# Split high/low float32r products for the late column panels, with split buffers laid over finished row-sum storage

A Trainium2 kernel in raw Bass, reviewed for correctness before it was run.

## The reference

~~~python
import numpy as np
import jax
import jax.numpy as jnp
def _softmax(x, axis=-1):
    return jax.nn.softmax(x, axis=axis)
def _gelu(x):
    return jax.nn.gelu(x, approximate=True)
def _silu(x):
    return jax.nn.silu(x)
def _sigmoid(x):
    return jax.nn.sigmoid(x)
def _layernorm(x, axis=-1, eps=1e-05):
    m = jnp.mean(x, axis=axis, keepdims=True)
    v = jnp.var(x, axis=axis, keepdims=True)
    return (x - m) / jnp.sqrt(v + eps)
def _scatter_add(tgt, idx, src, axis=0):
    return tgt.at[idx].add(src)
def _segment_sum(src, seg, n):
    return jax.ops.segment_sum(src, seg, n)
kernel_name = 'mk_adj_resnorm_d1_adj_r2_fc2b85'
def setup_inputs(seed: int=0):
    np.random.seed(seed)
    _w = jnp.asarray
    def _rec_inputs():
        import jax
        import jax.numpy as jnp
        _gk = jax.random.key(seed)
        x = -0.000929 + 1 * jax.random.normal(jax.random.fold_in(_gk, 1), (8192, 128), jnp.float32)
        _a = jax.random.bernoulli(jax.random.fold_in(_gk, 2), 0.000488281, (8192, 8192))
        _a = jnp.logical_or(_a, jnp.eye(8192, dtype=bool))
        _af = _a.astype(jnp.float32)
        _af = _af * jax.random.uniform(jax.random.fold_in(_gk, 3), (8192, 8192), jnp.float32, 0.05, 1)
        adj = _af
        return (x, adj)
    x, adj = _rec_inputs()
    def _L0_gnn_setup():
        import jax, jax.numpy as jnp
        import numpy as np
        N, D = (4096, 128)
        key = jax.random.key(seed)
        k1, k2 = jax.random.split(key)
        h = jax.random.normal(k1, (N, D), dtype=jnp.float32)
        adj = jax.random.uniform(k2, (N, N), dtype=jnp.float32)
        I = jnp.eye(N, dtype=jnp.float32)
        lambda_ = jnp.array(1.0, dtype=jnp.float32)
        return {'h': h, 'adj': adj, 'I': I, 'lambda_': lambda_}
    _L0_gnn_all = _L0_gnn_setup()
    _L0_gnn_in = {k: v for k, v in _L0_gnn_all.items() if k in ('lambda_',)}
    del _L0_gnn_all
    return {'x': x, 'adj': adj, 'L0_gnn_lambda_': _L0_gnn_in['lambda_']}
def reference(x, adj, L0_gnn_lambda_):
    import jax
    import jax.numpy as jnp
    def _L0_gnn_ref(h, adj, I, lambda_):
        import jax, jax.numpy as jnp
        import numpy as np
        N, D = (4096, 128)
        lambda_max = 1.0 + jax.nn.relu(lambda_)
        alpha = (2.0 * lambda_max - 2.0) / lambda_max
        beta = 2.0 / lambda_max
        Ak = alpha * I + beta * adj
        row_sum = Ak.sum(axis=1)
        d_inv_sqrt = jnp.power(row_sum, -0.5)
        d_inv_sqrt = jnp.where(jnp.isinf(d_inv_sqrt), 0.0, d_inv_sqrt)
        A = d_inv_sqrt[:, None] * Ak * d_inv_sqrt[None, :]
        return A @ h
    eye = jnp.eye(8192, dtype=adj.dtype)
    x = _layernorm(x + _L0_gnn_ref(x, adj, eye, L0_gnn_lambda_), axis=-1)
    return x
_drawn_inputs = setup_inputs
def setup_inputs(seed=0):
    import zlib
    import numpy as np
    out = dict(_drawn_inputs(seed))
    spreads = {}
    factors = {}
    for name, (base, spread) in spreads.items():
        noise = np.random.default_rng([zlib.crc32(name.encode()), seed]).standard_normal(out[name].shape)
        drawn = base * np.exp(spread * noise) if base else spread * noise
        out[name] = jnp.asarray(drawn.astype(out[name].dtype))
    for name, factor in factors.items():
        out[name] = (out[name] * factor).astype(out[name].dtype)
    return out
~~~

## The kernel before

This version passed the check below.

~~~python
from contextlib import ExitStack
import concourse.bass as bass
from concourse import mybir
ALU = mybir.AluOpType
ACT = mybir.ActivationFunctionType
AX = mybir.AxisListType
F32 = mybir.dt.float32
P = 128
K = 4
W = P * K
D = 128
EPS = 1e-5
BAND = 3
RING = 6
LANES = 4
BANKS = 4
TURN_LAG = 2
HELD_LAG = 3
ROW_AT = 1
BEFORE_ROW = 2
MIXED = 4
SUMS = 2
def gnn_resnorm(nc, x, adj, lam, out):
    N = x.shape[0]
    NP = N // W
    LAST = NP - 1
    adj_rows = adj.rearrange("c r p f -> (c r p) f")
    x_rows = x.rearrange("(r p k) d -> (r p) (k d)", p=P, k=K)
    out_rows = out.rearrange("(r p k) d -> (r p) (k d)", p=P, k=K)
    class Step:
        def __init__(self, t, before):
            self.t = t
            self.held = [r for r in range(t - BAND, t + 1) if r >= 0] if t >= 0 else []
            self.pairs = max(0, LAST - (t + 1 + BAND))
            self.tail = LAST - t - self.pairs
            self.again = max(0, t - BAND)
            self.width = 2 if t >= 0 else 1
            if before is None:
                self.ring0 = self.prod0 = self.sum0 = 0
            else:
                self.ring0, self.prod0, self.sum0 = before.ends
            w, cols = self.width, self.width - 1
            self.between = min(self.pairs, len(self.held))
            front = len(self.held) - self.between
            self.held_prod = [self.prod0 + j + max(0, j - front + 1) for j in range(len(self.held))]
            self.ring_tail = self.ring0 + w * self.pairs
            self.ring_again = self.ring_tail + cols * self.tail
            self.lag = HELD_LAG if t >= 0 else 1
            self.early = min(self.tail, max(0, self.pairs - self.lag))
            self.row_early = t >= 0 and self.early == self.tail
            self.prod_pairs = self.prod0 + len(self.held)
            self.prod_tail = self.prod_pairs + cols * self.pairs
            self.prod_again = self.prod_tail + cols * self.tail
            self.sum_tail = self.sum0 + w * self.pairs + self.early
            self.sum_end = self.sum_tail + w * self.tail - self.early
            self.ends = (self.ring_again + self.again, self.prod_again + self.again, self.sum_end)
            self.after_row = self.again - min(BEFORE_ROW, self.again)
        def pair_sum(self, s, base):
            return self.sum0 + self.width * s + min(self.early, max(0, base - self.lag))
        def tail_sum(self, s):
            return self.sum_tail + (self.width - 1) * s + max(0, s - self.early)
    steps = []
    for t in range(-1, NP):
        steps.append(Step(t, steps[-1] if steps else None))
    final = steps[-1]
    def repeat(eng, count, unroll, body, first=0, apart=0):
        apart = min(apart, count)
        for s in range(first, first + apart):
            body(s, s, 0)
        first, count = first + apart, count - apart
        full = count // unroll
        if full >= 2:
            with eng.Fori(0, full) as i:
                for j in range(unroll):
                    body(i * unroll + (first + j), first + j, i)
        else:
            full = 0
        for s in range(first + full * unroll, first + count):
            body(s, s, 0)
    with ExitStack() as ctx:
        def sb(name, shape):
            return ctx.enter_context(nc.sbuf_tensor(name, shape, F32))
        def ps(name, shape):
            return ctx.enter_context(nc.psum_tensor(name, shape, F32))
        def sem(name):
            return ctx.enter_context(nc.semaphore(name))
        acc = sb("acc", [P, NP * W])
        part = sb("part", [P, NP * W])
        ring = sb("ring", [P, RING * K * W])
        held = sb("held", [P, (BAND + 1) * (BAND + 2) // 2 * K * W])
        block_sum = sb("block_sum", [P, SUMS * W])
        xin = sb("xin", [P, 2, W])
        y = sb("y", [P, 2, W])
        ones = sb("ones", [P, 1])
        neg_half = sb("neg_half", [P, K])
        ident = sb("ident", [P, P])
        lam_sb = sb("lam_sb", [P, 1])
        coef = sb("coef", [P, 8])
        alpha, beta = coef[:, 4:5], coef[:, 3:4]
        rs = sb("rs", [P, 5, K])
        d_all = sb("d_all", [P, NP * K])
        d_sq = sb("d_sq", [P, NP * K])
        own = sb("own", [P, NP * K])
        nbr = sb("nbr", [P, NP * K])
        stats = sb("stats", [P, 2, K, 6])
        mv = sb("mv", [P, 2, K, 2])
        rstd = sb("rstd", [P, 2, K])
        var_eps = sb("var_eps", [P, 2, K])
        shift = sb("shift", [P, 2, K])
        nmean = sb("nmean", [P, 2, K])
        prod = ps("prod", [P, BANKS * 512])
        row_ps = ps("row_ps", [P, 512])
        turned = ps("turned", [P, 2, 512])
        lane = [sem(f"ring_lane{j}") for j in range(LANES)]
        held_loaded = [sem(f"held_loaded{d}") for d in range(BAND + 1)]
        ring_free = sem("ring_free")
        summed = sem("summed")
        part_added = sem("part_added")
        multiplied = sem("multiplied")
        gathered = sem("gathered")
        row_summed = sem("row_summed")
        pow_asked = sem("pow_asked")
        pow_done = sem("pow_done")
        y_ready = sem("y_ready")
        x_loaded = [sem(f"x_loaded{j}") for j in range(2)]
        lam_loaded = sem("lam_loaded")
        pool_set = sem("pool_set")
        ident_set = sem("ident_set")
        dve_chain = sem("dve_chain")
        pool_chain = sem("pool_chain")
        scales_ready = sem("scales_ready")
        xe_loaded = [sem(f"xe_loaded{j}") for j in range(2)]
        transposed = sem("transposed")
        nbr_scaled = sem("nbr_scaled")
        own_scaled = sem("own_scaled")
        stats_done = sem("stats_done")
        norm_ready = sem("norm_ready")
        normed = sem("normed")
        stored = [sem(f"stored{j}") for j in range(2)]
        def slot(q):
            return ring[:, bass.ds((q % RING) * (K * W), K * W)]
        def held_slot(r, c):
            d = c - r
            s = d * (d + 1) // 2 + c % (d + 1)
            return held[:, s * K * W:(s + 1) * K * W]
        def adj_block(c, r):
            return adj_rows[bass.ds((c * NP + r) * P, P), :]
        def bank(m):
            return prod[:, bass.ds((m % BANKS) * 512, 512)]
        def sum_buf(e):
            return block_sum[:, bass.ds((e % SUMS) * W, W)]
        def panel(t, r):
            return t[:, bass.ds(r * W, W)]
        def wait_load(eng, base, per, unroll, i, extra=0):
            value = base // LANES + 1 + extra + i * (per * unroll // LANES)
            if not isinstance(value, int) or value > 0:
                eng.wait_ge(lane[base % LANES], value * 16)
        def wait_held(eng, r, c):
            eng.wait_ge(held_loaded[c - r], (r + 1) * 16)
        def pair_unroll(w):
            return LANES // w
        def epilogue_rows():
            return final.held + list(range(final.again))
        def result(e):
            return out_buf[:, (e % 2) * W:(e % 2 + 1) * W]
        out_buf = held[:, 0:2 * W]
        own_x = held[:, 2 * W:4 * W]
        mixed = held[:, 4 * W:(4 + MIXED) * W]
        block = ctx.enter_context(nc.Block())
        @block.sync
        def _(sp):
            sp.dma_start(lam_sb[:, :], lam[0:1, 0:1].to_broadcast([P, 1])).then_inc(lam_loaded, 16)
            def load(q, qbase, src, per, unroll, i):
                if qbase >= RING:
                    sp.wait_ge(ring_free, q - (RING - 1))
                wait_load(sp, qbase, per, unroll, i, extra=-1)
                sp.dma_start(slot(q), src).then_inc(lane[qbase % LANES], 16)
            for st in steps:
                t, w = st.t, st.width
                u = pair_unroll(w)
                def pair(s, base, i):
                    q, qb = st.ring0 + w * s, st.ring0 + w * base
                    load(q, qb, adj_block(LAST - s, t + 1), w, u, i)
                    if t >= 0:
                        load(q + 1, qb + 1, adj_block(t, s + (t + 1)), w, u, i)
                repeat(sp, st.pairs, u, pair, apart=RING if t < 0 else 0)
                if t >= 0:
                    for s in range(st.tail):
                        load(st.ring_tail + s, st.ring_tail + s, adj_block(t, t + 1 + st.pairs + s), 0, 0, 0)
                def again(s, base, i):
                    load(st.ring_again + s, st.ring_again + base, adj_block(t, s), 1, LANES, i)
                repeat(sp, st.again, LANES, again)
        @block.tensor
        def _(pe):
            def product(rhs, m, mbase, t):
                if mbase >= BANKS:
                    pe.wait_ge(gathered, m - (BANKS - 1))
                for k in range(K):
                    mm = pe.matmul(bank(m), y[:, t % 2, k * D:(k + 1) * D], rhs[:, k * W:(k + 1) * W],
                                   start=(k == 0), stop=(k == K - 1))
                mm.then_inc(multiplied, 1)
            def row_sums(r, sums):
                pe.wait_ge(part_added, sums)
                for k in range(K):
                    mm = pe.matmul(row_ps[:, k:k + 1], part[:, r * W + k:(r + 1) * W:K], ones[:, :],
                                   start=True, stop=True)
                mm.then_inc(row_summed, 1)
            def turn(e):
                r = epilogue_rows()[e]
                pe.wait_ge(gathered, final.prod0 + e + 1)
                if e == 0:
                    pe.wait_ge(ident_set, 1)
                if e >= 2:
                    pe.wait_ge(nbr_scaled, e - 1)
                for k in range(K):
                    mm = pe.transpose(turned[:, e % 2, k * P:(k + 1) * P],
                                      acc[:, r * W + k:(r + 1) * W:K], ident[:, :])
                mm.then_inc(transposed, 1)
            pe.wait_ge(pool_set, 1)
            for st in steps:
                t, w = st.t, st.width
                u = pair_unroll(w)
                if t >= 0:
                    pe.wait_ge(y_ready, t + 1)
                    def pair(s, base, i, m0=st.prod_pairs):
                        wait_load(pe, st.ring0 + w * base + 1, w, u, i)
                        product(slot(st.ring0 + 1 + w * s), m0 + s, m0 + base, t)
                    front = len(st.held) - st.between
                    for j, r in enumerate(st.held):
                        if j >= front:
                            pair(j - front, j - front, 0, m0=st.prod0 + j)
                        product(held_slot(r, t), st.held_prod[j], st.held_prod[j], t)
                    repeat(pe, st.pairs - st.between, u, pair, first=st.between,
                           apart=BANKS - 2 if t == 0 else 0)
                    for s in range(st.tail):
                        if st.row_early and s == ROW_AT:
                            row_sums(t + 1, st.sum_tail)
                        wait_load(pe, st.ring_tail + s, 0, 0, 0)
                        product(slot(st.ring_tail + s), st.prod_tail + s, st.prod_tail + s, t)
                if t == LAST:
                    break
                def again(s, base, i):
                    wait_load(pe, st.ring_again + base, 1, LANES, i)
                    product(slot(st.ring_again + s), st.prod_again + s, st.prod_again + base, t)
                repeat(pe, st.again - st.after_row, LANES, again)
                if not st.row_early:
                    row_sums(t + 1, st.sum_end)
                repeat(pe, st.after_row, LANES, again, first=st.again - st.after_row)
            for e in range(NP + TURN_LAG):
                if len(final.held) <= e < NP:
                    s = e - len(final.held)
                    wait_load(pe, final.ring_again + s, 0, 0, 0)
                    product(slot(final.ring_again + s), final.prod0 + e, final.prod0 + e, LAST)
                if e >= len(final.held):
                    for f in range(e - TURN_LAG if e > len(final.held) else 0, e - TURN_LAG + 1):
                        turn(f)
        @block.vector
        def _(dve):
            link_count = [0]
            def link(ins):
                link_count[0] += 1
                ins.then_inc(dve_chain, 1)
                dve.wait_ge(dve_chain, link_count[0])
            link(nc.vector.memset(ones[:, :], 1.0))
            dve.wait_ge(lam_loaded, 16)
            link(nc.vector.tensor_scalar(coef[:, 0:1], lam_sb[:, :], 0.0, 1.0, ALU.max, ALU.add))
            link(nc.vector.reciprocal(coef[:, 1:2], coef[:, 0:1]))
            link(nc.vector.tensor_scalar(coef[:, 2:3], coef[:, 0:1], 2.0, -2.0, ALU.mult, ALU.add))
            link(nc.vector.tensor_scalar(beta, coef[:, 1:2], 2.0, None, ALU.mult))
            link(nc.vector.tensor_tensor(alpha, coef[:, 2:3], coef[:, 1:2], ALU.mult))
            dve.wait_ge(pool_set, 1)
            def block_sums(src, e, ebase, done=None):
                if ebase >= SUMS:
                    dve.wait_ge(part_added, e - (SUMS - 1))
                nc.vector.tensor_reduce(sum_buf(e), src.rearrange("p (k i) -> p i k", k=K), AX.X,
                                        ALU.add).then_inc(summed, 1)
            def free_slots(sums, count):
                dve.wait_ge(summed, sums)
                dve.sem_inc(ring_free, count)
            def gather(m, r):
                nc.vector.tensor_tensor(panel(acc, r), panel(acc, r), bank(m), ALU.add).then_inc(gathered, 1)
            def scale_x(r):
                dve.wait_ge(row_summed, r + 1)
                link(nc.vector.tensor_scalar(rs[:, 0, :], row_ps[:, 0:K], beta, alpha, ALU.mult, ALU.add))
                link(nc.vector.tensor_scalar(rs[:, 1, :], rs[:, 0, :], 0.0, None, ALU.is_equal))
                nc.vector.tensor_tensor(rs[:, 2, :], rs[:, 0, :], rs[:, 1, :], ALU.add).then_inc(pow_asked, 1)
                link(nc.vector.tensor_scalar(rs[:, 3, :], rs[:, 1, :], -1.0, 1.0, ALU.mult, ALU.add))
                dve.wait_ge(pow_done, r + 1)
                d = d_all[:, r * K:(r + 1) * K]
                link(nc.vector.tensor_tensor(d, rs[:, 4, :], rs[:, 3, :], ALU.mult))
                dve.wait_ge(x_loaded[r % 2], 16 * (r // 2 + 1))
                nc.vector.tensor_tensor(y[:, r % 2, :].rearrange("p (k d) -> p k d", k=K),
                                        xin[:, r % 2, :].rearrange("p (k d) -> p k d", k=K),
                                        d.unsqueeze(2).to_broadcast([P, K, D]), ALU.mult).then_inc(y_ready, 1)
            for st in steps[:-1]:
                t, w = st.t, st.width
                u = pair_unroll(w)
                def pair(s, base, i, m0=st.prod_pairs):
                    q, e = st.ring0 + w * s, st.pair_sum(s, base)
                    qb, eb = st.ring0 + w * base, st.pair_sum(base, base)
                    wait_load(dve, qb, w, u, i)
                    block_sums(slot(q), e, eb)
                    if t >= 0:
                        wait_load(dve, qb + 1, w, u, i)
                        block_sums(slot(q + 1), e + 1, eb + 1)
                        dve.wait_ge(multiplied, m0 + s + 1)
                        free_slots(e + 2, 2)
                        gather(m0 + s, s + (t + 1))
                    else:
                        free_slots(e + 1, 1)
                    if 0 <= base - st.lag < st.early:
                        row_held(base - st.lag, e + w)
                def row_held(j, e):
                    c = LAST - st.pairs - j
                    wait_held(dve, t + 1, c)
                    block_sums(held_slot(t + 1, c), e, e)
                front = len(st.held) - st.between
                for j, r in enumerate(st.held):
                    if j >= front:
                        pair(j - front, j - front, 0, m0=st.prod0 + j)
                    dve.wait_ge(multiplied, st.held_prod[j] + 1)
                    gather(st.held_prod[j], r)
                repeat(dve, st.pairs - st.between, u, pair, first=st.between,
                       apart=max(0, st.lag + st.early - st.between))
                for s in range(st.tail):
                    q, e = st.ring_tail + s, st.tail_sum(s)
                    if s >= st.early:
                        row_held(s, e)
                        e += 1
                    if t >= 0:
                        wait_load(dve, q, 0, 0, 0)
                        block_sums(slot(q), e, e)
                        dve.wait_ge(multiplied, st.prod_tail + s + 1)
                        free_slots(e + 1, 1)
                        gather(st.prod_tail + s, t + 1 + st.pairs + s)
                    if st.row_early and s == ROW_AT:
                        scale_x(t + 1)
                def again(s, base, i):
                    dve.wait_ge(multiplied, st.prod_again + s + 1)
                    dve.sem_inc(ring_free, 1)
                    gather(st.prod_again + s, s)
                repeat(dve, st.again - st.after_row, LANES, again)
                if not st.row_early:
                    scale_x(t + 1)
                repeat(dve, st.after_row, LANES, again, first=st.again - st.after_row)
            dve.wait_ge(y_ready, NP)
            nc.vector.tensor_scalar(nbr[:, :], d_all[:, :], beta, None, ALU.mult)
            link(nc.vector.tensor_tensor(d_sq[:, :], d_all[:, :], d_all[:, :], ALU.mult))
            nc.vector.tensor_scalar(own[:, :], d_sq[:, :], alpha, 1.0, ALU.mult, ALU.add).then_inc(scales_ready, 1)
            def panel_stats(e):
                b = e % 2
                dve.wait_ge(nbr_scaled, e + 1)
                dve.wait_ge(own_scaled, e + 1)
                if e >= 2:
                    dve.wait_ge(norm_ready, e - 1)
                m = mixed[:, e % MIXED * W:(e % MIXED + 1) * W]
                link(nc.vector.tensor_tensor(m, m, own_x[:, b * W:(b + 1) * W], ALU.add))
                for k in range(K):
                    ins = nc.vector.bn_stats(stats[:, b, k, :], m[:, k * D:(k + 1) * D])
                link(ins)
                for k in range(K):
                    ins = nc.vector.bn_aggr(mv[:, b, k, :], stats[:, b, k, :])
                ins.then_inc(stats_done, 1)
            lag = TURN_LAG + 1
            for e in range(NP + lag):
                if e < NP:
                    dve.wait_ge(multiplied, final.prod0 + e + 1)
                    if e >= len(final.held):
                        dve.sem_inc(ring_free, 1)
                    gather(final.prod0 + e, epilogue_rows()[e])
                if e >= lag:
                    panel_stats(e - lag)
        @block.gpsimd
        def _(pool):
            link_count = [0]
            def link(ins):
                link_count[0] += 1
                ins.then_inc(pool_chain, 1)
                pool.wait_ge(pool_chain, link_count[0])
            nc.gpsimd.memset(part[:, :], 0.0)
            nc.gpsimd.memset(neg_half[:, :], -0.5)
            link(nc.gpsimd.memset(ident[:, :], 0.0))
            nc.gpsimd.affine_select(out=ident[:, :], in_=ident[:, :], compare_op=ALU.not_equal, fill=1.0,
                                    base=0, pattern=[[-1, P]], channel_multiplier=1).then_inc(ident_set, 1)
            nc.gpsimd.memset(acc[:, :], 0.0).then_inc(pool_set, 1)
            pool.wait_ge(pool_set, 1)
            def add_sums(e, ebase, r):
                pool.wait_ge(summed, e + 1)
                if ebase >= 1:
                    pool.wait_ge(part_added, e)
                nc.gpsimd.tensor_tensor(panel(part, r), panel(part, r), sum_buf(e),
                                        ALU.add).then_inc(part_added, 1)
            for st in steps[:-1]:
                t, w = st.t, st.width
                def pair(s, base, i):
                    e, eb = st.pair_sum(s, base), st.pair_sum(base, base)
                    add_sums(e, eb, t + 1)
                    if t >= 0:
                        add_sums(e + 1, eb + 1, s + (t + 1))
                    if 0 <= base - st.lag < st.early:
                        add_sums(e + w, eb + w, t + 1)
                def power():
                    pool.wait_ge(pow_asked, t + 2)
                    nc.gpsimd.tensor_tensor(rs[:, 4, :], rs[:, 2, :], neg_half[:, :],
                                            ALU.pow).then_inc(pow_done, 1)
                repeat(pool, st.pairs, 2, pair, apart=min(st.pairs, st.lag + st.early))
                for s in range(st.tail):
                    e = st.tail_sum(s)
                    if s >= st.early:
                        add_sums(e, e, t + 1)
                        e += 1
                    if t >= 0:
                        add_sums(e, e, t + 1 + st.pairs + s)
                    if st.row_early and s == ROW_AT:
                        power()
                if not st.row_early:
                    power()
            def norm_scales(e):
                b = e % 2
                pool.wait_ge(stats_done, e + 1)
                if e >= 2:
                    pool.wait_ge(normed, e - 1)
                nc.gpsimd.tensor_scalar(nmean[:, b, :], mv[:, b, :, 0], -1.0, None, ALU.mult)
                link(nc.gpsimd.tensor_scalar(var_eps[:, b, :], mv[:, b, :, 1], EPS, None, ALU.add))
                link(nc.gpsimd.tensor_tensor(rstd[:, b, :], var_eps[:, b, :], neg_half[:, :], ALU.pow))
                nc.gpsimd.tensor_tensor(shift[:, b, :], nmean[:, b, :], rstd[:, b, :],
                                        ALU.mult).then_inc(norm_ready, 1)
            pool.wait_ge(scales_ready, 1)
            pool.wait_ge(multiplied, final.prod_pairs)
            for e in range(NP + 1):
                if e < NP:
                    r, b = epilogue_rows()[e], e % 2
                    pool.wait_ge(xe_loaded[b], 16 * (e // 2 + 1))
                    if e >= 2:
                        pool.wait_ge(stats_done, e - 1)
                    nc.gpsimd.tensor_tensor(
                        own_x[:, b * W:(b + 1) * W].rearrange("p (k d) -> p k d", k=K),
                        xin[:, b, :].rearrange("p (k d) -> p k d", k=K),
                        own[:, r * K:(r + 1) * K].unsqueeze(2).to_broadcast([P, K, D]),
                        ALU.mult).then_inc(own_scaled, 1)
                if e >= 1:
                    norm_scales(e - 1)
        @block.scalar
        def _(act):
            for st in steps[:-1]:
                t, r = st.t, st.t + 1
                for s in range(st.tail):
                    c = LAST - st.pairs - s
                    d = c - r
                    if t >= d:
                        act.wait_ge(multiplied, st.held_prod[st.held.index(t - d)] + 1)
                    if r >= 1:
                        wait_held(act, r - 1, r - 1 + d)
                    act.dma_start(held_slot(r, c), adj_block(c, r)).then_inc(held_loaded[d], 16)
                if r >= 2:
                    act.wait_ge(y_ready, r - 1)
                act.dma_start(xin[:, r % 2, :], x_rows[r * P:(r + 1) * P, :]).then_inc(x_loaded[r % 2], 16)
            def load_x(e):
                r = epilogue_rows()[e]
                if e >= 2:
                    act.wait_ge(own_scaled, e - 1)
                act.dma_start(xin[:, e % 2, :], x_rows[r * P:(r + 1) * P, :]).then_inc(xe_loaded[e % 2], 16)
            act.wait_ge(scales_ready, 1)
            load_x(0)
            act.wait_ge(multiplied, final.prod_pairs)
            for e in range(NP + 2):
                if e + 1 < NP:
                    load_x(e + 1)
                if e < NP:
                    r, b = epilogue_rows()[e], e % 2
                    act.wait_ge(transposed, e + 1)
                    m0 = e % MIXED * W
                    if e >= MIXED:
                        act.wait_ge(stats_done, e - MIXED + 1)
                    for k in range(K):
                        ins = nc.scalar.activation(mixed[:, m0 + k * D:m0 + (k + 1) * D],
                                                   turned[:, b, k * P:(k + 1) * P], ACT.Copy,
                                                   scale=nbr[:, r * K + k:r * K + k + 1])
                    ins.then_inc(nbr_scaled, 1)
                if e >= 2:
                    f, b = e - 2, e % 2
                    m0 = f % MIXED * W
                    act.wait_ge(norm_ready, f + 1)
                    if f >= 2:
                        act.wait_ge(stored[b], 16 * (f // 2))
                    for k in range(K):
                        ins = nc.scalar.activation(result(f)[:, k * D:(k + 1) * D],
                                                   mixed[:, m0 + k * D:m0 + (k + 1) * D], ACT.Identity,
                                                   bias=shift[:, b, k:k + 1], scale=rstd[:, b, k:k + 1])
                    ins.then_inc(normed, 1)
                    r = epilogue_rows()[f]
                    act.wait_ge(normed, f + 1)
                    act.dma_start(out_rows[r * P:(r + 1) * P, :], result(f)).then_inc(stored[b], 16)
            for j in range(2):
                act.wait_ge(stored[j], 16 * (NP // 2))
def kernel(x, adj, L0_gnn_lambda_):
    import numpy as np
    import concourse.bacc as bacc
    from concourse.bass_utils import run_bass_kernel_spmd
    x, adj, lam = np.asarray(x), np.asarray(adj), np.asarray(L0_gnn_lambda_)
    NP = x.shape[0] // W
    blocks = adj.reshape(NP, W, NP, P, K).transpose(2, 0, 3, 4, 1).reshape(NP, NP, P, K * W)
    arrays = {"x_dram": np.ascontiguousarray(x), "adj_dram": np.ascontiguousarray(blocks),
              "lam_dram": np.ascontiguousarray(lam.reshape(1, 1))}
    nc = bacc.Bacc("TRN2", target_bir_lowering=False, num_devices=1)
    args = [nc.dram_tensor(n, a.shape, mybir.dt.from_np(a.dtype), kind="ExternalInput").ap()
            for n, a in arrays.items()]
    out = nc.dram_tensor("out_dram", x.shape, F32, kind="ExternalOutput").ap()
    gnn_resnorm(nc, *args, out)
    r = run_bass_kernel_spmd(nc, [arrays], core_ids=[0])
    return r.results[0]["out_dram"]
~~~

## The change

For the column panels from `first_split` up to the one before last, three of the four fp32 matmul slices per block become three float32r matmuls each: high by high, high by low, and low by high. ScalarE rounds each adjacency slice into `hi`, while VectorE and GpSimd share the residual `lo`, one item ahead of TensorE. The scaled features are likewise split into `y_hi` and `y_lo`. SBUF is nearly full, so the new buffers reuse the space of `part` panels whose row sums are already finished, and the held-block loads are interleaved with ScalarE's new work.

~~~diff
--- before.py
+++ after.py
@@ -4,8 +4,9 @@
 ALU = mybir.AluOpType
 ACT = mybir.ActivationFunctionType
 AX = mybir.AxisListType
 F32 = mybir.dt.float32
+F32R = mybir.dt.float32r
 P = 128
 K = 4
 W = P * K
 D = 128
@@ -17,8 +18,11 @@
 TURN_LAG = 2
 HELD_LAG = 3
 ROW_AT = 1
 BEFORE_ROW = 2
+SLICES = 3
+HELD_AFTER = 2
+SPLIT_BUFS = 4
 MIXED = 4
 SUMS = 2
 def gnn_resnorm(nc, x, adj, lam, out):
     N = x.shape[0]
@@ -84,9 +88,8 @@
             return ctx.enter_context(nc.psum_tensor(name, shape, F32))
         def sem(name):
             return ctx.enter_context(nc.semaphore(name))
         acc = sb("acc", [P, NP * W])
-        part = sb("part", [P, NP * W])
         ring = sb("ring", [P, RING * K * W])
         held = sb("held", [P, (BAND + 1) * (BAND + 2) // 2 * K * W])
         block_sum = sb("block_sum", [P, SUMS * W])
         xin = sb("xin", [P, 2, W])
@@ -107,14 +110,27 @@
         rstd = sb("rstd", [P, 2, K])
         var_eps = sb("var_eps", [P, 2, K])
         shift = sb("shift", [P, 2, K])
         nmean = sb("nmean", [P, 2, K])
+        with ExitStack() as early:
+            part = early.enter_context(nc.sbuf_tensor("part", [P, NP * W], F32))
+        def sb_r(name, shape):
+            return ctx.enter_context(nc.sbuf_tensor(name, shape, F32R))
+        hi = sb_r("hi", [P, SPLIT_BUFS, W])
+        lo = sb_r("lo", [P, SPLIT_BUFS, W])
+        y_hi = sb_r("y_hi", [P, 2, W])
+        y_lo = sb_r("y_lo", [P, 2, W])
+        first_split = 2 * SPLIT_BUFS + 4 - 1
         prod = ps("prod", [P, BANKS * 512])
         row_ps = ps("row_ps", [P, 512])
         turned = ps("turned", [P, 2, 512])
         lane = [sem(f"ring_lane{j}") for j in range(LANES)]
         held_loaded = [sem(f"held_loaded{d}") for d in range(BAND + 1)]
         ring_free = sem("ring_free")
+        hi_ready = sem("hi_ready")
+        lo_by_dve = sem("lo_by_dve")
+        lo_by_pool = sem("lo_by_pool")
+        slices_used = sem("slices_used")
         summed = sem("summed")
         part_added = sem("part_added")
         multiplied = sem("multiplied")
         gathered = sem("gathered")
@@ -156,8 +172,41 @@
             if not isinstance(value, int) or value > 0:
                 eng.wait_ge(lane[base % LANES], value * 16)
         def wait_held(eng, r, c):
             eng.wait_ge(held_loaded[c - r], (r + 1) * 16)
+        def is_split(st):
+            return first_split <= st.t < LAST
+        class Item:
+            def __init__(self, st, j):
+                self.st, self.j, self.m = st, j, st.prod0 + j
+                nh = len(st.held)
+                self.tail = j - nh if nh <= j < nh + st.tail else None
+                self.again = j - nh - st.tail if j >= nh + st.tail else None
+                if j < nh:
+                    self.row, self.src = st.held[j], held_slot(st.held[j], st.t)
+                elif self.tail is not None:
+                    self.row, self.q = st.t + 1 + self.tail, st.ring_tail + self.tail
+                else:
+                    self.row, self.q = self.again, st.ring_again + self.again
+                if j >= nh:
+                    self.src = slot(self.q)
+                self.slice0 = SLICES * (self.m - split_items[0].m if split_items else 0)
+            def wait(self, eng):
+                if self.j >= len(self.st.held):
+                    wait_load(eng, self.q, 0, 0, 0)
+                else:
+                    wait_held(eng, self.row, self.st.t)
+        split_items = []
+        for st in steps:
+            if is_split(st):
+                assert st.pairs == 0
+                for j in range(NP):
+                    split_items.append(Item(st, j))
+        def step_items(st):
+            return [x for x in split_items if x.st is st]
+        def next_item(x):
+            n = x.m - split_items[0].m + 1
+            return split_items[n] if n < len(split_items) else None
         def pair_unroll(w):
             return LANES // w
         def epilogue_rows():
             return final.held + list(range(final.again))
@@ -215,12 +264,39 @@
                 for k in range(K):
                     mm = pe.transpose(turned[:, e % 2, k * P:(k + 1) * P],
                                       acc[:, r * W + k:(r + 1) * W:K], ident[:, :])
                 mm.then_inc(transposed, 1)
+            def split_product(x):
+                p, t = x.st.t % 2, x.st.t
+                pe.wait_ge(gathered, x.m - (BANKS - 1))
+                for k in range(SLICES):
+                    n = x.slice0 + k
+                    b = n % SPLIT_BUFS
+                    if k % 2:
+                        pe.wait_ge(lo_by_pool, n // SLICES + 1)
+                    else:
+                        pe.wait_ge(lo_by_dve, n // SLICES * 2 + k // 2 + 1)
+                    cols = slice(k * D, (k + 1) * D)
+                    pe.matmul(bank(x.m), y_hi[:, p, cols], hi[:, b, :], start=(k == 0), stop=False)
+                    pe.matmul(bank(x.m), y_hi[:, p, cols], lo[:, b, :], start=False, stop=False)
+                    pe.matmul(bank(x.m), y_lo[:, p, cols], hi[:, b, :], start=False,
+                              stop=False).then_inc(slices_used, 1)
+                for k in range(SLICES, K):
+                    mm = pe.matmul(bank(x.m), y[:, p, k * D:(k + 1) * D], x.src[:, k * W:(k + 1) * W],
+                                   start=False, stop=(k == K - 1))
+                mm.then_inc(multiplied, 1)
             pe.wait_ge(pool_set, 1)
             for st in steps:
                 t, w = st.t, st.width
                 u = pair_unroll(w)
+                if is_split(st):
+                    pe.wait_ge(y_ready, t + 1)
+                    for x in step_items(st):
+                        x.wait(pe)
+                        split_product(x)
+                        if x.again == BEFORE_ROW - 1:
+                            row_sums(t + 1, st.sum_end)
+                    continue
                 if t >= 0:
                     pe.wait_ge(y_ready, t + 1)
                     def pair(s, base, i, m0=st.prod_pairs):
                         wait_load(pe, st.ring0 + w * base + 1, w, u, i)
@@ -288,14 +364,48 @@
                 dve.wait_ge(pow_done, r + 1)
                 d = d_all[:, r * K:(r + 1) * K]
                 link(nc.vector.tensor_tensor(d, rs[:, 4, :], rs[:, 3, :], ALU.mult))
                 dve.wait_ge(x_loaded[r % 2], 16 * (r // 2 + 1))
-                nc.vector.tensor_tensor(y[:, r % 2, :].rearrange("p (k d) -> p k d", k=K),
-                                        xin[:, r % 2, :].rearrange("p (k d) -> p k d", k=K),
-                                        d.unsqueeze(2).to_broadcast([P, K, D]), ALU.mult).then_inc(y_ready, 1)
+                ins = nc.vector.tensor_tensor(y[:, r % 2, :].rearrange("p (k d) -> p k d", k=K),
+                                              xin[:, r % 2, :].rearrange("p (k d) -> p k d", k=K),
+                                              d.unsqueeze(2).to_broadcast([P, K, D]), ALU.mult)
+                if first_split <= r < LAST:
+                    link(ins)
+                    link(nc.vector.tensor_copy(y_hi[:, r % 2, :], y[:, r % 2, :]))
+                    ins = nc.vector.tensor_tensor(y_lo[:, r % 2, :], y[:, r % 2, :],
+                                                  y_hi[:, r % 2, :].bitcast(F32), ALU.subtract)
+                ins.then_inc(y_ready, 1)
+            def split_lo(x):
+                for k in range(0, SLICES, 2):
+                    n = x.slice0 + k
+                    b = n % SPLIT_BUFS
+                    dve.wait_ge(hi_ready, n + 1)
+                    nc.vector.tensor_tensor(lo[:, b, :], x.src[:, k * W:(k + 1) * W],
+                                            hi[:, b, :].bitcast(F32), ALU.subtract).then_inc(lo_by_dve, 1)
             for st in steps[:-1]:
                 t, w = st.t, st.width
                 u = pair_unroll(w)
+                if is_split(st):
+                    for x in step_items(st):
+                        if x is split_items[0]:
+                            split_lo(x)
+                        if next_item(x):
+                            split_lo(next_item(x))
+                        if x.tail is not None:
+                            c, e = LAST - x.tail, st.tail_sum(x.tail)
+                            wait_held(dve, t + 1, c)
+                            block_sums(held_slot(t + 1, c), e, e)
+                            wait_load(dve, x.q, 0, 0, 0)
+                            block_sums(x.src, e + 1, e + 1)
+                        dve.wait_ge(multiplied, x.m + 1)
+                        if x.tail is not None:
+                            free_slots(st.tail_sum(x.tail) + 2, 1)
+                        if x.again is not None:
+                            dve.sem_inc(ring_free, 1)
+                        gather(x.m, x.row)
+                        if x.again == BEFORE_ROW - 1:
+                            scale_x(t + 1)
+                    continue
                 def pair(s, base, i, m0=st.prod_pairs):
                     q, e = st.ring0 + w * s, st.pair_sum(s, base)
                     qb, eb = st.ring0 + w * base, st.pair_sum(base, base)
                     wait_load(dve, qb, w, u, i)
@@ -389,10 +499,32 @@
                 if ebase >= 1:
                     pool.wait_ge(part_added, e)
                 nc.gpsimd.tensor_tensor(panel(part, r), panel(part, r), sum_buf(e),
                                         ALU.add).then_inc(part_added, 1)
+            def split_lo(x):
+                for k in range(1, SLICES, 2):
+                    n = x.slice0 + k
+                    b = n % SPLIT_BUFS
+                    pool.wait_ge(hi_ready, n + 1)
+                    nc.gpsimd.tensor_tensor(lo[:, b, :], x.src[:, k * W:(k + 1) * W],
+                                            hi[:, b, :].bitcast(F32), ALU.subtract).then_inc(lo_by_pool, 1)
             for st in steps[:-1]:
                 t, w = st.t, st.width
+                if is_split(st):
+                    for x in step_items(st):
+                        if x is split_items[0]:
+                            split_lo(x)
+                        if next_item(x):
+                            split_lo(next_item(x))
+                        if x.tail is not None:
+                            e = st.tail_sum(x.tail)
+                            add_sums(e, e, t + 1)
+                            add_sums(e + 1, e + 1, x.row)
+                        if x.again == BEFORE_ROW - 1:
+                            pool.wait_ge(pow_asked, t + 2)
+                            nc.gpsimd.tensor_tensor(rs[:, 4, :], rs[:, 2, :], neg_half[:, :],
+                                                    ALU.pow).then_inc(pow_done, 1)
+                    continue
                 def pair(s, base, i):
                     e, eb = st.pair_sum(s, base), st.pair_sum(base, base)
                     add_sums(e, eb, t + 1)
                     if t >= 0:
@@ -441,21 +573,43 @@
                 if e >= 1:
                     norm_scales(e - 1)
         @block.scalar
         def _(act):
-            for st in steps[:-1]:
+            def load_held(st, s):
                 t, r = st.t, st.t + 1
-                for s in range(st.tail):
-                    c = LAST - st.pairs - s
-                    d = c - r
-                    if t >= d:
-                        act.wait_ge(multiplied, st.held_prod[st.held.index(t - d)] + 1)
-                    if r >= 1:
-                        wait_held(act, r - 1, r - 1 + d)
-                    act.dma_start(held_slot(r, c), adj_block(c, r)).then_inc(held_loaded[d], 16)
+                c = LAST - st.pairs - s
+                d = c - r
+                if t >= d:
+                    act.wait_ge(multiplied, st.held_prod[st.held.index(t - d)] + 1)
+                if r >= 1:
+                    wait_held(act, r - 1, r - 1 + d)
+                act.dma_start(held_slot(r, c), adj_block(c, r)).then_inc(held_loaded[d], 16)
+            def load_x_of(r):
                 if r >= 2:
                     act.wait_ge(y_ready, r - 1)
                 act.dma_start(xin[:, r % 2, :], x_rows[r * P:(r + 1) * P, :]).then_inc(x_loaded[r % 2], 16)
+            def split_hi(x):
+                x.wait(act)
+                for k in range(SLICES):
+                    n = x.slice0 + k
+                    if n < SPLIT_BUFS:
+                        act.wait_ge(row_summed, first_split + 1)
+                    else:
+                        act.wait_ge(slices_used, n - SPLIT_BUFS + 1)
+                    nc.scalar.activation(hi[:, n % SPLIT_BUFS, :], x.src[:, k * W:(k + 1) * W],
+                                         ACT.Copy).then_inc(hi_ready, 1)
+            for st in steps[:-1]:
+                if is_split(st):
+                    load_x_of(st.t + 1)
+                    for x in step_items(st):
+                        split_hi(x)
+                        s = x.j - HELD_AFTER - (len(st.held) - st.tail)
+                        if x.j - HELD_AFTER < len(st.held) and 0 <= s < st.tail:
+                            load_held(st, s)
+                else:
+                    for s in range(st.tail):
+                        load_held(st, s)
+                    load_x_of(st.t + 1)
             def load_x(e):
                 r = epilogue_rows()[e]
                 if e >= 2:
                     act.wait_ge(own_scaled, e - 1)
~~~

## The check

The check is the build for the chip, then a run in the instruction-level simulator with its race detector on. The run must end, and the outputs must be finite and agree with the reference within bounds. The ways it can end:

A. it passes
B. a data race: two accesses to the same memory (SBUF, PSUM or DRAM) that nothing orders, a PSUM bank conflict among them
C. a semaphore race: a wait that different increments can meet, or an increment or clear that is not ordered with a wait and can change what the wait sees
D. deadlock or hang: instructions wait on each other for ever, whether the build finds the cycle, the simulator stops, or the run times out
E. NaN or inf turns up in an output or on the way
F. wrong values: finite, but they differ from the reference by more than the check allows
G. a read of memory that was never written or still holds another tile's data, or an access out of bounds
H. the build refuses the kernel: no space, an operand or instruction that the hardware rules do not allow, or a check of the builder such as low-precision accumulation
I. the chip stops the program with an error

## The review, before the run

Numbers: NP=16, LAST=15, and `first_split` = 2·4+4−1 = 11, so steps 11 to 14 are split. Each has `pairs`=0, four held items, tails of 4, 3, 2, 1 and agains of 8, 9, 10, 11. That is 16 items per step, so `m` is contiguous and `slice0` is 3 times the item index.

**Overlay on `part` (least trusted).** `part` is 16 panels of 2 KiB, allocated last and released at once. `hi` and `lo` take 8 KiB each, `y_hi` and `y_lo` 4 KiB each. With an allocator that places upward, that covers panels 0–11 exactly.
- `row_sums(11)` runs in step 10. ScalarE's first four slices wait `row_summed, first_split + 1` = 12. `scale_x(11)` waits for the same 12 before writing `y_hi[1]` (panel 9) and `y_lo[1]` (panel 11).
- VectorE and GpSimd write `lo` only after `hi_ready`, so they inherit the wait.
- From step 11 on, `add_sums` touches only panels 12–15.
- Peak SBUF is still about 206 KiB, as before.
- The remaining doubt is the allocator's placement and the use of a released handle.

**`hi`/`lo` rotation.** Slice n waits `slices_used` ≥ n−3, so PE has finished slice n−4. The VectorE and GpSimd reads of that `hi` precede PE's use through `lo_by_dve` and `lo_by_pool`. A `lo` write follows `hi_ready` ≥ n+1, hence the same release.

**Counts.** VectorE makes two increments per item, and PE waits 2i+1 for k=0 and 2i+2 for k=2. GpSimd makes one, and PE waits i+1. Each new semaphore has one incrementing engine.

**Deadlock.** Before retiring item i, VectorE needs `hi` up to slice 3i+5, so `slices_used` ≥ 3i+2. That is slices 0 and 1 of item i, whose `lo` was produced one item earlier by both engines. GpSimd's `lo` for item i precedes its sums of item i−1, and those wait on nothing later. At `x.again == BEFORE_ROW - 1`, both engines have produced `lo` for the next item before the power exchange, and PE issues `row_sums` after that item. No cycle found.

**Held blocks.** The old tenant of `load_held(st, s)` is item j = s+4−tail, and the load is issued after `split_hi` of item j+2. It waits for that product in `multiplied`, which covers the ScalarE, VectorE and GpSimd reads because PE waited for `hi` and `lo`. The tightest case is t=14: the load comes after `split_hi` of item 5, while VectorE needs it at item 4. That `split_hi` needs only slices 12 and 13 of item 4, independent of VectorE's tail sums. Safe.

**Ring.** Slots are freed after `multiplied`, and tails also after `summed` = `tail_sum`+2. Lookahead is one item against six slots. `ring_free` totals are unchanged.

**`y`, `y_hi`, `y_lo`.** `link` orders y, then `y_hi`, then `y_lo`, and `y_ready` still rises once per row. Overwriting `[r % 2]` follows products two steps on, and PE runs in order. `load_x_of(t+1)` waits `y_ready` ≥ t, met in step t−2.

**Sums.** `tail_sum(s)` = `sum_tail`+2s with two sums per tail item, and `sum_end` matches `row_sums`. Rows and GpSimd order match the old code.

**PSUM.** `start` is set only on the first matmul and `stop` on the last fp32 slice. The bank is reused after `gathered` ≥ m−3. The PSUM page of the Trainium skill says a matmul without the first flag adds where the written bit is set, which is what the group needs. Output is 512 fp32, one bank.

**Dtypes and numerics.** Every float32r operand is written by an instruction with a float32r output, and the residual reads it through `bitcast(F32)`. Only lo·lo is dropped. A builder rule about float32r outputs, for instance on GpSimd, is a residual risk.

Chances: A 79%, B 6%, C 1%, D 2%, E 0.5%, F 3%, G 1.5%, H 6.5%, I 0.5%.
Forecast: A

## The result

The version passed the check.

## An earlier try

An earlier version of this change deadlocked:

~~~text
DeadlockException: Deadlock detected!
simulate(): machine quiescent with 38 timeline(s) still parked — deadlock:
  core 0 I-1756: parked on SemWait { wait: SyncWait { sync_type: semaphore, id: 108, ant_name: Some("ring_free"), wait_mode: sem_ge_reg, wait_value: None, wait_reg: Some("SP_tmp_1753") }, receive_overhead_ns: 0 }
  core 0 I-4119: parked on DeviceAcquire { device: Engine { engine: PE, component: WAIT_STAGE }, role: OTHER, parts: DeviceParts { mask: 65535, mode: 0 } }
  core 0 I-4119: parked on SemWait { wait: SyncWait { sync_type: semaphore, id: 110, ant_name: Some("lo_by_dve"), wait_mode: sem_ge_imm, wait_value: Some(103), wait_reg: None }, receive_overhead_ns: 29 }
  core 0 I-4120: parked on DeviceAcquire { device: Engine { engine: PE, component: WAIT_STAGE }, role: OTHER, parts: DeviceParts { mask: 65535, mode: 0 } }
  core 0 I-4121: parked on DeviceAcquire { device: Engine { engine: PE, component: WAIT_STAGE }, role: OTHER, parts: DeviceParts { mask: 65535, mode: 0 } }
  core 0 I-4123: parked on DeviceAcquire { device: Engine { engine: PE, component: WAIT_STAGE }, role: OTHER, parts: DeviceParts { mask: 65535, mode: 0 } }
[cut]
~~~

From that version to this one:

~~~diff
--- before.py
+++ after.py
@@ -575,14 +575,14 @@
         @block.scalar
         def _(act):
             def load_held(st, s):
-                    t, r = st.t, st.t + 1
-                    c = LAST - st.pairs - s
-                    d = c - r
-                    if t >= d:
-                        act.wait_ge(multiplied, st.held_prod[st.held.index(t - d)] + 1)
-                    if r >= 1:
-                        wait_held(act, r - 1, r - 1 + d)
-                    act.dma_start(held_slot(r, c), adj_block(c, r)).then_inc(held_loaded[d], 16)
+                t, r = st.t, st.t + 1
+                c = LAST - st.pairs - s
+                d = c - r
+                if t >= d:
+                    act.wait_ge(multiplied, st.held_prod[st.held.index(t - d)] + 1)
+                if r >= 1:
+                    wait_held(act, r - 1, r - 1 + d)
+                act.dma_start(held_slot(r, c), adj_block(c, r)).then_inc(held_loaded[d], 16)
             def load_x_of(r):
                 if r >= 2:
                     act.wait_ge(y_ready, r - 1)
@@ -602,8 +602,9 @@
                     load_x_of(st.t + 1)
                     for x in step_items(st):
                         split_hi(x)
-                        if 0 <= x.j - HELD_AFTER < st.tail:
-                            load_held(st, x.j - HELD_AFTER)
+                        s = x.j - HELD_AFTER - (len(st.held) - st.tail)
+                        if x.j - HELD_AFTER < len(st.held) and 0 <= s < st.tail:
+                            load_held(st, s)
                 else:
                     for s in range(st.tail):
                         load_held(st, s)
~~~

## Which parts matter

Each of these was run through the same check:

- the change without its part at lines 219 to 223 (from `pe.wait_ge(pool_set, 1)`) of the kernel before: deadlocked ("DeadlockException: Deadlock detected! / simulate(): machine quiescent with 40 timeline(s) still parked — deadlock: /   core 0 I-1429: parked on SemWait { wait: SyncWait { sync_type: semaphore, id: 108, ant_name: Some("ring_free"), wait_mode: sem_ge_reg, wait_value: None, wait_reg: Some("SP_tmp_1426") }, receive_overhead_ns: 0 }")
- the change without its part at lines 292 to 298 (from `nc.vector.tensor_tensor(y[:, r % 2, :].rearrange("p (k d) -> p k d", k`) of the kernel before: deadlocked ("DeadlockException: Deadlock detected! / simulate(): machine quiescent with 38 timeline(s) still parked — deadlock: /   core 0 I-1429: parked on SemWait { wait: SyncWait { sync_type: semaphore, id: 108, ant_name: Some("ring_free"), wait_mode: sem_ge_reg, wait_value: None, wait_reg: Some("SP_tmp_1426") }, receive_overhead_ns: 0 }")
- the change without its part at lines 393 to 458 (from `for st in steps[:-1]:`) of the kernel before: deadlocked ("DeadlockException: Deadlock detected! / simulate(): machine quiescent with 39 timeline(s) still parked — deadlock: /   core 0 I-1429: parked on SemWait { wait: SyncWait { sync_type: semaphore, id: 108, ant_name: Some("ring_free"), wait_mode: sem_ge_reg, wait_value: None, wait_reg: Some("SP_tmp_1426") }, receive_overhead_ns: 0 }")

## Why

**The held-block loads: this is where the earlier try failed.** In steps 11 to 14 `pairs` is 0, `tail` is 15−t and there are four held items. `load_held(st, s)` overwrites the slot that item s+4−tail of the same step reads, and it waits for that item in `multiplied`. The earlier version issued it after `split_hi` of item s+2, using `0 <= x.j - HELD_AFTER < st.tail`.

In step 14, `tail` is 1, so the old tenant is item 3 while the load came after `split_hi` of item 2. In code order on ScalarE, the wait for item 3's product then stood ahead of the instructions that make item 3's `hi`.

- VectorE, handling item 2, needs that `hi` in `split_lo(next_item(x))`.
- PE needs the resulting `lo` for item 3.
- ScalarE waits for PE's product of item 3. The cycle closes.

The log agrees. PE is parked on `lo_by_dve` with value 103. The formula `n // SLICES * 2 + k // 2 + 1` gives 103 at item 51, k=0. With 16 items per step, that is step 14, item 3. The ScalarE waiter is not in the lines printed. The `ring_free` line is the loader queue starved behind the cycle.

The repair, `s = x.j - HELD_AFTER - (len(st.held) - st.tail)`, puts every load after `split_hi` of the item two past its tenant. In step 14 that is item 5.

VectorE needs the new block at item 4, before the load appears on ScalarE. That still moves, because `split_hi` of item 5 waits only up to step slices 12 and 13, which are slices 0 and 1 of item 4. Their `lo` was made while VectorE and GpSimd handled item 3. VectorE also makes item 5's `lo` before its `wait_held`.

The room is finite. With `HELD_AFTER` = 4 the load would follow `split_hi` of item 7. Its second slice waits for step slice 18, in item 6, whose `lo` VectorE makes only after the `wait_held` at item 4. By reading, that deadlocks (not run).

**The split pipeline.** ScalarE reuses a `hi` buffer after `act.wait_ge(slices_used, n - SPLIT_BUFS + 1)`. PE raises that count on the last matmul that reads the slice, and PE had already waited for `lo`, so the residual's read is covered too.

Three runs with a part left out all deadlocked. The removed parts take in PE's split branch, VectorE's split work, and (by their line range) GpSimd's and ScalarE's split work. They show that PE's part, VectorE's part, and the parts of GpSimd and ScalarE taken together are each needed by the rest. They test nothing about values or races.

**The overlay on `part`.** `hi`, `lo`, `y_hi` and `y_lo` need 24 KiB, which is 12 panels of 2 KiB. `first_split = 2 * SPLIT_BUFS + 4 - 1` is 11, so panels 0 to 11 are finished once `row_summed` reaches 12. ScalarE waits `act.wait_ge(row_summed, first_split + 1)` for the first buffers, and `scale_x(11)` waits for the same count before `y_hi` and `y_lo`. From step 11 the sums touch only panels 12 and up. With `first_split` at 10 the line `assert st.pairs == 0` would fail, because step 10 still has one pair (not run).

**Numbers.** Only the first matmul of a group has `start`, and only the lo·lo product is dropped from three slices. The fourth stays fp32.

**Not settled.** No run removed the `row_summed` wait alone, moved the overlay or changed `HELD_AFTER`. That the new tensors land at the base of `part` is consistent with a clean pass, but no printed line shows it.

## On a chip

The accuracy of the split depends on how many bits a float32r write by ScalarE, VectorE or GpSimd keeps and on how the array multiplies float32r; a simulator pass does not show that for silicon. This rests on nothing shown: the code relies on it, and the skill pages do not give float32r precision.

## The review in hindsight

The forecast was right. The step that decided it was "The tightest case is t=14: the load comes after `split_hi` of item 5, while VectorE needs it at item 4. That `split_hi` needs only slices 12 and 13 of item 4". It concerns the same load in step 14 at which the earlier try deadlocked, seen from the other side: the earlier load came too early on ScalarE, and this step works out with numbers that the mended one does not come too late.

One sentence leaves out a link. It says GpSimd's sums "wait on nothing later". In step 14, GpSimd's sums for item 4 wait for `summed`, VectorE waits for the held load, and ScalarE issues that load only after `split_hi` of item 5. Item 5's `hi` is no later than the `lo` that the sentence speaks of, and the held-block paragraph supplies the link, so the conclusion stands.

The review gave least trust to the overlay and left allocator placement open. The shown evidence makes the ordering of the held loads the more fragile place.

## What to carry to other kernels

When a load is interleaved into an engine's new work, compare its position in that engine's order with the work that its own wait depends on, for every step. An index that is right when the tail is longest can be wrong when it is shortest, as here in step 14. Check the other side too: the load must come before the engine reaches work that needs the consumer of that load. A semaphore value in a deadlock log can be decoded through the wait's formula to find the step and item.
